# A change to a kernel

A Trainium2 kernel in raw Bass. Each change is traced through the code before it is run; then its result is given, and at the end why.

## The inputs

From the reference program:

~~~python
kernel_name = 'mk_lm_tower_d1_tok_ids1024_r4_ae537c'
~~~

The reference program's inputs, by name, type and shape:

~~~text
x: int32 [2, 2048]
L0_tok_emb_table: float32 [64, 179]
L0_tok_proj_w: float32 [77, 2112]
L0_tok_proj_b: float32 [77]
L0_tok_window: float32 [64]
L0_attn_Wq: float32 [256, 256]
L0_attn_bq: float32 [256]
L0_attn_Wk: float32 [256, 256]
L0_attn_bk: float32 [256]
L0_attn_Wv: float32 [256, 256]
L0_attn_bv: float32 [256]
L0_ffn_router_w: float32 [256, 8]
L0_ffn_router_b: float32 [8]
L0_ffn_w1: float32 [8, 256, 512]
L0_ffn_b1: float32 [8, 512]
L0_ffn_w2: float32 [8, 512, 256]
L0_ffn_b2: float32 [8, 256]
~~~

## The kernel

This version passes the check below. Parts that the changes do not touch are left out, as marked.

~~~python
from contextlib import ExitStack
import numpy as np
import concourse.bass as bass
from concourse import mybir
ALU = mybir.AluOpType
ACT = mybir.ActivationFunctionType
AX = mybir.AxisListType
F32 = mybir.dt.float32
F16 = mybir.dt.float16
BF16 = mybir.dt.bfloat16
I32 = mybir.dt.int32
P = 128
B, L = 2, 2048
TOK = B * L
V, NF, FR = 64, 33, 33
H, DE = 256, 179
DS = H - DE
NFP = 17
KZ = V + FR + 1
GRP, NG = 512, TOK // 512
NT = TOK // P
TPG = GRP // P
WCTX = 2
WIN = GRP + 2 * WCTX
KEYS = P + 2 * WCTX
HW = WIN // 2
OW = H + 8 + 1
E, FF = 8, 512
CAP = 1280
ST = CAP // P
HS = ST // 2
HALF = HS * P
CH = HALF // 2
NHALF = 2 * E
FT = FF // P
PAIRS0 = 10
PEEL = 3
TC = 8
XR = 4
EXTRA = 384
NV = 5
EPS = 1e-5
DFT_SCALE = 256.0
X_SCALE = 16.0
W_SCALE = 256.0
FRAMES_PER_BANK = 512 // (2 * NFP)
C_DFT = 0
C_IOTA = C_DFT + 4 * NFP
C_PART = C_IOTA + P
C_ID = C_PART + 1
C_TRI = C_ID + P
C_SUM = C_TRI + P
C_ROW97 = C_SUM + (NG // 2) ** 2
# ... lines 54 to 60 stand in the diff
        return
    eng.wait_ge(sem, value)
def wait_apart(eng, sem, value):
    if isinstance(value, int) and value <= 0:
        return
    eng.wait_ge(sem, value)
    if not isinstance(value, int):
        eng.nop(nofuse=True)
def at(ap, i):
    if isinstance(i, int):
# ... lines 71 to 73 left out
def build(nc, ids_frames, ids_win, window, emb, proj_w, proj_b, wq, wk, wv, bqk, bv, wr, br,
          w1, b1, w2, b2, consts, frames_of, masks, out):
    with ExitStack() as ctx:
        def sb(name, shape, dt=F32):
            return ctx.enter_context(nc.sbuf_tensor(name, shape, dt))
        def sem(name):
            return ctx.enter_context(nc.semaphore(name))
        w1s = sb("w1s", [P, 2, E, 2, FF], F16)
        w2s = sb("w2s", [P, 2, E, FT, H], F16)
        b1s = sb("b1s", [P, E, FT])
        b2s = sb("b2s", [2, E, H], F16)
        con = sb("con", [P, NCONST])
        tok_idx = sb("tok_idx", [P, E, ST], I32)
        tok_w = sb("tok_w", [P, E, ST])
        vals = sb("vals", [P, E, NV, NT], BF16)
        pos_lo = sb("pos_lo", [P, E, NT], BF16)
        pos_hi = sb("pos_hi", [P, E, NT], BF16)
        lane_of = sb("lane_of", [P, P, TC], BF16)
# ... lines 92 to 97 stand in the diff
        reg_z = sb("reg_z", [P, 2 * NG * WIN])
        reg_w = sb("reg_w", [P, 2048])
        reg_a = sb("reg_a", [P, 8960])
        reg_p = sb("reg_p", [P, 2 * TPG * H])
        def carve(region, at, parts, dims, dt=F32, first=0):
            size = {F32: 4, I32: 4, F16: 2, BF16: 2}[dt]
            n = int(np.prod(dims))
            words = (n * size + 3) // 4
            ap = region[first:first + parts, at:at + words]
            if dt != F32:
                ap = ap.bitcast(dt)
            if len(dims) > 1:
                names = [f"d{i}" for i in range(len(dims))]
                ap = ap.rearrange(f"p ({' '.join(names)}) -> p {' '.join(names)}",
                                  **{m: d for m, d in zip(names[1:], dims[1:])})
            return ap
# ... lines 114 to 144 left out
        pr = work(P, [TPG, KEYS])
        zm, zm_odd = (carve(reg_a, used - k * TPG * KEYS, KZ, [2, HW]) for k in (1, 2))
        prT = work(P, [GRP])
        prE = work(2 * WCTX, [TPG, 32])
        ut = work(P, [TPG + 1, KZ])
        yT = work(KZ, [GRP])
        inv_std = work(KZ, [2, WIN])
# ... lines 152 to 158 left out
        half_gap = work(P, [TPG])
        var2 = work(P, [TPG])
        seed = work(P, [TPG], I32)
        root_a = work(P, [TPG])
        root_t = work(P, [TPG])
# ... lines 164 to 174 stand in the diff
        posi = carve(reg_a, E * NT * 28 + NT * 12, P, [E, NT], I32)
        wq_s = carve(reg_p, 0, P, [2, H])
        wk_s = carve(reg_p, 512, P, [2, H])
        wv_s = carve(reg_p, 1024, P, [2, H])
        wr_s = sb("wr_s", [P, 2, E])
        ta = sb("ta", [KZ, B, OW])
        tb = sb("tb", [KZ, B, OW])
        tcT = sb("tcT", [P, 2, B, KZ])
        tvT = sb("tvT", [P, 2, B, KZ])
        qT = sb("qT", [P, 2, B, KZ])
        kT = sb("kT", [P, 2, B, KZ])
        ball = sb("ball", [KZ, B, KZ])
        mall = sb("mall", [KZ, B, KZ])
        tmean = sb("tmean", [KZ, 4, B])
        bqk_s = sb("bqk_s", [P, 2, 2])
        br_s = sb("br_s", [P, E])
        win_s = sb("win_s", [P, 1])
        ids_f = carve(reg_h, 7722, P, [B * FR], I32)
        wd = carve(reg_h, 7788, P, [2, 2 * NFP])
# ... lines 194 to 197 left out
        epsr = sb("epsr", [P, 1])
        r16 = sb("r16", [P, NT])
        hout = carve(reg_p, 0, P, [2, TPG, H])
        b2f = carve(reg_p, 0, 2, [E, H])
        bank = [ctx.enter_context(nc.psum_tensor(f"bank{i}", [P, 512], F32)) for i in range(8)]
        bank_s = [bank[0], bank[1]]
        x2_dram = nc.dram_tensor("x2_rows", [TOK, 2 * H], F16, kind="Internal").ap()
        inv_dram = nc.dram_tensor("inv_rows", [NG, WIN], F32, kind="Internal").ap()
# ... lines 206 to 217 left out
        v_done, v_chain, tb_centred, b_done, b_ready = (sem(n) for n in (
            "v_done", "v_chain", "tb_centred", "b_done", "b_ready"))
        tvT_done, tvT_ready, lr_done, tabs_ready = (sem(n) for n in (
            "tvT_done", "tvT_ready", "lr_done", "tabs_ready"))
        z_ready, mz_done, zm_ready, zm_used, sd_ready, rinv_ready, inv_landed, one_landed = (sem(n) for n in (
# ... lines 223 to 234 left out
        rt_chain, logits_ready, exps_ready, counts_ready, ranks_done, vals_ready = (sem(n) for n in (
            "rt_chain", "logits_ready", "exps_ready", "counts_ready", "ranks_done", "vals_ready"))
        eqs_ready, rhs_ready, tab_done, tab_copied, tab_chain, table_ready = (sem(n) for n in (
# ... lines 238 to 240 left out
        y_done, y_ready, b2_hi, b2_ready, misc_ready = (sem(n) for n in (
# ... lines 242 to 248 left out
        part_f = con[:, C_PART:C_PART + 1]
# ... lines 250 to 252 left out
        def load_stage(eng, n):
            src, k = ((w1_v, 2), (w2_v, FT))[n % 2]
# ... lines 255 to 260 left out
        def _(sp):
# ... lines 262 to 264 left out
            sp.dma_start(con[:, :], consts).then_inc(ld_con, 16)
# ... lines 266 to 269 left out
            for dst, src in ((wq_s, wq), (wk_s, wk), (wv_s, wv), (wr_s[:, :, :], wr)):
                sp.dma_start(dst, src.rearrange("(k p) n -> p k n", p=P)).then_inc(ld_proj, 16)
            sp.dma_start(bqk_s[:, :, :], bqk).then_inc(ld_proj, 16)
            sp.dma_start(bv_s, bv).then_inc(ld_proj, 16)
            sp.dma_start(br_s[:, :], br.partition_broadcast(P)).then_inc(ld_proj, 16)
# ... lines 275 to 291 left out
            def spread_inverse(g):
                wait(sp, u_ready, 2 * (g - 1))
                wait(sp, inv_landed, 16 * g)
                src = inv_dram[g:g + 1, :] if isinstance(g, int) else inv_dram[bass.ds(g, 1), :]
                dst = inv_std[0:KZ - 1, g % 2, :] if isinstance(g, int) else \
                    inv_std[0:KZ - 1, bass.ds(g % 2, 1), :].rearrange("p o w -> p (o w)")
                sp.dma_start(dst, src.partition_broadcast(KZ - 1)).then_inc(inv_landed, 16)
# ... lines 299 to 327 left out
        def _(pool):
            nc.gpsimd.memset(ta[:, :, :], 0.0).then_inc(t_zero, 1)
            nc.gpsimd.memset(tb[:, :, :], 0.0).then_inc(t_zero, 1)
            nc.gpsimd.memset(sixteen[:, :], X_SCALE).then_inc(t_zero, 1)
            def pair_low(n):
                dst = (w1s, w2s)[n % 2]
                pool.wait_ge(pair_hi, n + 1)
                nc.gpsimd.tensor_tensor(dst[:, 1, n // 2, :, :].rearrange("p k c -> p (k c)"), stage[n],
                                        dst[:, 0, n // 2, :, :].rearrange("p k c -> p (k c)"),
                                        ALU.subtract).then_inc(stage_free, 1)
            def inverse(g):
# ... lines 339 to 341 left out
                for it in range(3):
                    if it:
                        pool.wait_ge(newton, k)
                    nc.gpsimd.tensor_tensor(root_t, r, r, ALU.mult).then_inc(newton, 1)
                    pool.wait_ge(newton, k + 1)
                    nc.gpsimd.tensor_tensor(root_t, root_t, var2, ALU.mult).then_inc(newton, 1)
                    pool.wait_ge(newton, k + 2)
                    nc.gpsimd.tensor_scalar(root_t, root_t, -0.5, 1.5, ALU.mult, ALU.add).then_inc(newton, 1)
                    pool.wait_ge(newton, k + 3)
                    nc.gpsimd.tensor_tensor(root_a, r, root_t, ALU.mult).then_inc(newton, 1)
# ... lines 352 to 354 left out
                dst = r16[:, TPG * g:TPG * (g + 1)] if isinstance(g, int) else r16[:, bass.ds(TPG * g, TPG)]
                nc.gpsimd.tensor_tensor(dst, root_a, sixteen[:, :], ALU.mult).then_inc(newton, 1)
            def residual(g, j):
                pool.wait_ge(hc_ready, (g + 1) * TPG)
                wait(pool, hout_sent[j], 8 * (g - j))
                for t in range(TPG):
                    row = at(hc, g * TPG + t)
                    nc.gpsimd.tensor_tensor(hout[:, j, t, :], row[:, 0:H],
                                            row[:, OW - 1:OW].to_broadcast([P, H]), ALU.add).then_inc(hout_ready, 1)
# ... lines 364 to 373 left out
            for n in range(TPG * (NG - 2), NT):
# ... lines 375 to 378 left out
                nc.gpsimd.tensor_scalar(low_tmp, hc[:, n, 0:H], r16[:, n:n + 1], None,
                                        ALU.mult).then_inc(low_chain, 1)
                pool.wait_ge(low_chain, k + 1)
                nc.gpsimd.tensor_tensor(row[:, H:2 * H], low_tmp, row[:, 0:H],
                                        ALU.subtract).then_inc(x_lo, 1)
# ... lines 384 to 398 left out
            def scatter(e, h, count):
# ... lines 400 to 407 left out
                for s in range(HS):
                    wait_apart(pool, y_ready, HS * k + s + 1)
                    nc.gpsimd.indirect_dma_start(
                        out=out.rearrange("t p c -> (t p) c"),
                        out_offset=bass.IndirectOffsetOnAxis(ap=sidx[:, h, s:s + 1], axis=0),
                        in_=y[:, h, s, :], in_offset=None, compute_op=ALU.add).then_inc(scattered[h], 16)
# ... lines 414 to 419 left out
            def step(i, more):
                base = 4 + 4 * i
                scatter(i, 0, base + 1)
                if more:
                    gather(i + 2, 0)
                    send_gather(0, base + 2)
                    gather(i + 2, 1)
                    send_gather(1, base + 3)
                scatter(i, 1, base + (4 if more else 2))
# ... lines 429 to 438 left out
        def _(act):
            for b in range(B):
                act.wait_ge(t_zero, 1)
                act.dma_start(ta[0:V, b, 0:DE], emb).then_inc(ld_emb, 16)
# ... lines 443 to 474 left out
            nc.scalar.activation(ball[:, :, :].rearrange("p b k -> p (b k)"), bank[4][0:KZ, 0:B * KZ],
                                 ACT.Copy, scale=H ** -0.5).then_inc(b_ready, 1)
            for half in range(2):
# ... lines 478 to 481 left out
                for hf in range(2):
                    nc.scalar.activation(sd[:, hf, :], bank[2 + hf][0:NG // 2, 0:HW], ACT.Sqrt, scale=1.0 / H,
                                         bias=epsr[0:NG // 2, 0:1]).then_inc(sd_ready, 1)
# ... lines 485 to 554 left out
            act.wait_ge(logits_ready, 1)
# ... lines 556 to 564 left out
            def gelus(e, par):
                for f in range(FT):
                    for c in range(2):
# ... lines 568 to 572 left out
                        nc.scalar.activation(gel[:, c, :], bank[2 + c][:, 0:CH], ACT.Gelu, bias=bias,
                                             scale=1.0 / (X_SCALE * W_SCALE)).then_inc(gelu_done, 1)
            def weighted(e, par, more):
# ... lines 576 to 578 left out
                for s in range(HS):
# ... lines 580 to 582 left out
                    col = HS * par + s
# ... lines 584 to 591 left out
            def step(i, more):
                gelus(i, 1)
                weighted(i, 0, more)
                if more:
                    gelus(i + 1, 0)
                weighted(i, 1, more)
# ... lines 598 to 602 left out
        def _(dve):
            chain = {}
            def then(ins, s):
                chain[id(s)] = chain.get(id(s), 0) + 1
                ins.then_inc(s, 1)
                dve.wait_ge(s, chain[id(s)])
# ... lines 609 to 611 left out
            then(nc.vector.tensor_scalar(wdf, con[:, C_DFT:C_DFT + 4 * NFP], win_s[:, 0:1], DFT_SCALE,
                                         ALU.mult, ALU.mult), wd_chain)
            then(nc.vector.tensor_copy(wd_hi.rearrange("p a b -> p (a b)"), wdf), wd_chain)
            nc.vector.tensor_copy(wd16[0:V, :, :], wd_hi[0:V, :, :]).then_inc(wd_ready, 1)
            nc.vector.tensor_tensor(wd16[V:P, :, :], wd[V:P, :, :], wd_hi[V:P, :, :],
                                    ALU.subtract).then_inc(wd_ready, 1)
            for first, n in chunks:
                nc.vector.tensor_tensor(
                    onehot[:, first:first + n, :],
                    ids_f[:, first:first + n].unsqueeze(2).to_broadcast([P, n, V]),
                    con[:, C_IOTA:C_IOTA + V].unsqueeze(1).to_broadcast([P, n, V]),
                    ALU.is_equal).then_inc(oh_ready, 1)
            dve.wait_ge(ld_win, 16)
            nc.vector.tensor_scalar(zall[0:V, :, :].rearrange("p g w -> p (g w)"),
                                    ids.rearrange("p g w -> p (g w)"), part_f[0:V, :], None,
                                    ALU.is_equal).then_inc(z_ready, 1)
            nc.vector.memset(epsr[:, :], EPS).then_inc(misc_ready, 1)
            nc.vector.memset(ones16[:, :], X_SCALE).then_inc(misc_ready, 1)
            nc.vector.tensor_copy(lane_of[:, :, :], iota_f.unsqueeze(2).to_broadcast([P, P, TC])
                                  ).then_inc(misc_ready, 1)
# ... lines 632 to 637 stand in the diff
            nc.vector.tensor_scalar(sq_floor, m2.rearrange("p f j -> p (f j)"), 1e-30, None,
                                    ALU.max).then_inc(m2_done, 1)
            dve.wait_ge(root_done, 1)
            nc.vector.scalar_tensor_tensor(mag.rearrange("p j f -> p f j"), m2, 0.0, root, ALU.is_gt,
                                           ALU.mult).then_inc(mag_done, 1)
# ... lines 643 to 646 left out
            then(nc.vector.tensor_tensor(ta[V:V + FR, :, DE:H],
                                         bank[1][V:V + FR, 0:B * DS].rearrange("p (b d) -> p b d", b=B),
                                         pbs[V:V + FR, :].unsqueeze(1).to_broadcast([FR, B, DS]),
                                         ALU.add), t_chain)
            def centre(tab_ap, src, m, chain_sem, done):
                then(nc.vector.tensor_reduce(tmean[:, m, :], src, AX.X, ALU.add), chain_sem)
                then(nc.vector.tensor_scalar(tmean[:, m + 1, :], tmean[:, m, :], 1.0 / H, None,
                                             ALU.mult), chain_sem)
                nc.vector.tensor_tensor(tab_ap[:, :, 0:H], src,
                                        tmean[:, m + 1, :].unsqueeze(2).to_broadcast([KZ, B, H]),
                                        ALU.subtract).then_inc(done, 1)
                nc.vector.tensor_copy(tab_ap[:, :, OW - 1], tmean[:, m + 1, :]).then_inc(done, 1)
# ... lines 659 to 664 left out
            for n, dst in enumerate((qT, kT)):
                nc.vector.tensor_copy(dst[:, :, :, KZ - 1],
                                      bqk_s[:, n, :].unsqueeze(2).to_broadcast([P, 2, B])).then_inc(qk_ready, 1)
            dve.wait_ge(ld_zc, 16)
            def times_z(g):
# ... lines 670 to 673 left out
                for hf in range(2):
                    nc.vector.tensor_tensor(to[:, hf, :], bank[bk + hf][0:KZ, 0:HW],
                                            zall[:, g, hf * HW:(hf + 1) * HW], ALU.mult).then_inc(zm_ready, 1)
            def invert(half):
                dve.wait_ge(sd_ready, 2 * (half + 1))
                wait(dve, rows_sent, 16 * half)
                nc.vector.reciprocal(rinv.rearrange("p h w -> p (h w)"),
                                     sd.rearrange("p h w -> p (h w)")).then_inc(rinv_ready, 1)
            times_z(0)
            dve.wait_ge(v_done, 1)
            centre(tb, bank[5][0:KZ, :].rearrange("p (b c) -> p b c", b=B), 2, v_chain, tb_centred)
            for g in range(1, 6):
                times_z(g)
            invert(0)
            dve.wait_ge(tvT_done, 1)
            nc.vector.tensor_copy(tvT[:, :, :, :].rearrange("p k b z -> p (k b z)"),
# ... lines 690 to 701 stand in the diff
                nc.vector.tensor_copy(bcur, at(ball, g // (NG // B))).then_inc(u_ready, 1)
                dve.wait_ge(one_landed, 16)
                dve.wait_ge(inv_landed, 16 * (g + 1))
                nc.vector.tensor_tensor(u, at(zall, g), at(inv_std, g % 2), ALU.mult).then_inc(u_ready, 1)
            def scores(g):
# ... lines 707 to 709 left out
                for hf in range(2):
                    nc.vector.tensor_tensor(sm[:, 2 * hf:2 * hf + 2, :],
                                            bank_s[hf][:, 0:2 * KEYS].rearrange("p (t k) -> p t k", t=2),
                                            m[:, 2 * hf:2 * hf + 2, :], ALU.add).then_inc(masked, 1)
                dve.wait_ge(masked, 2 * (g + 1))
                nc.vector.tensor_reduce(mx, sm, AX.X, ALU.max).then_inc(max_ready, 1)
                dve.wait_ge(max_ready, g + 1)
                nc.vector.tensor_scalar(nmx, mx, -1.0, None, ALU.mult).then_inc(nmax_ready, 1)
            def probs(g):
                dve.wait_ge(exp_done, TPG * (g + 1))
                nc.vector.reciprocal(prec, psum_row).then_inc(rec_ready, 1)
                dve.wait_ge(rec_ready, g + 1)
                nc.vector.tensor_tensor(pr, pr, prec.unsqueeze(2).to_broadcast([P, TPG, KEYS]),
                                        ALU.mult).then_inc(probs_ready, 1)
            def queries(g):
                wait(dve, o_done, TPG * g)
                nc.vector.tensor_copy(zq, at(zall, g)[:, WCTX:WCTX + GRP]).then_inc(zq_ready, 1)
# ... lines 727 to 733 left out
            def variance(g):
# ... lines 735 to 738 left out
                nc.vector.tensor_tensor(var2, stats[:, :, 2], stats[:, :, 5], ALU.add).then_inc(var_chain, 1)
                dve.wait_ge(var_chain, 4 * g + 2)
                nc.vector.scalar_tensor_tensor(half_gap, half_gap, H / 4.0, half_gap, ALU.mult,
                                               ALU.mult).then_inc(var_chain, 1)
                dve.wait_ge(var_chain, 4 * g + 3)
                nc.vector.tensor_tensor(var2, var2, half_gap, ALU.add).then_inc(var_chain, 1)
                dve.wait_ge(var_chain, 4 * g + 4)
                nc.vector.tensor_scalar(var2, var2, 1.0 / H, EPS, ALU.mult, ALU.add).then_inc(var_chain2, 1)
                dve.wait_ge(var_chain2, g + 1)
                nc.vector.tensor_scalar(seed, var2.bitcast(I32), -0.5, float(0x5f3759df), ALU.mult,
                                        ALU.add).then_inc(seed_ready, 1)
            def rows_low(g, tiles):
                for t in tiles:
# ... lines 752 to 755 left out
                    nc.vector.scalar_tensor_tensor(row[:, H:2 * H], at(hc, n)[:, 0:H], scale, row[:, 0:H],
                                                   ALU.mult, ALU.subtract).then_inc(x_lo, 1)
            def attend(g):
                num = isinstance(g, int)
                more, more2, low = not num or g + 1 < NG, not num or g + 2 < NG, not num or g >= 2
# ... lines 761 to 764 left out
                if low:
                    rows_low(g - 2, (0, 1))
                if more:
                    probs(g + 1)
                spreads(g)
                variance(g)
                if more:
                    queries(g + 1)
# ... lines 773 to 778 stand in the diff
            queries(0)
            probs(0)
            for g in range(PEEL):
                attend(g)
            with dve.Fori(PEEL, NG - 2) as g:
                attend(g)
            attend(NG - 2)
            attend(NG - 1)
            dve.wait_ge(newton, 13 * NG)
            def et(v):
# ... lines 789 to 857 stand in the diff
                    return ap[:, one, :].rearrange("p o a -> p (o a)")
                return ap[:, one, :, :].rearrange("p o a b -> p (o a) b")
            def spread(e):
                wait(dve, tab_done, e)
# ... lines 862 to 873 stand in the diff
                                      bank[6][:, 0:NV * ST]).then_inc(tab_copied, 1)
                dve.wait_ge(tab_copied, e + 1)
                stt(of(tok_idx[:, :, :], e), tab[:, 1, :], float(P), tab[:, 0, :], ALU.mult, ALU.add
                    ).then_inc(tab_chain, 1)
                tt(tab[:, 2, :], tab[:, 2, :], tab[:, 3, :], ALU.add).then_inc(tab_chain, 1)
                dve.wait_ge(tab_chain, 3 * e + 2)
                tt(tab[:, 2, :], tab[:, 2, :], tab[:, 4, :], ALU.add).then_inc(tab_chain, 1)
                dve.wait_ge(tab_chain, 3 * e + 3)
                ts(of(tok_w[:, :, :], e), tab[:, 2, :], 1.0 / (X_SCALE * W_SCALE), None, ALU.mult
# ... lines 883 to 889 left out
            then(ts(notp[:, :], con[0:2, C_PART:C_PART + 1], -1.0, 1.0, ALU.mult, ALU.add), b2_hi)
            then(ts(b2f[:, :, :], b2f[:, :, :], W_SCALE, None, ALU.mult), b2_hi)
# ... lines 892 to 894 left out
            stt(b2s[:, :, :].rearrange("p e c -> p (e c)"), b2s[:, :, :].rearrange("p e c -> p (e c)"),
                notp[:, 0:1], b2f[:, :, :].rearrange("p e c -> p (e c)"), ALU.mult,
                ALU.add).then_inc(b2_ready, 1)
            def pairs(e, par):
                for f in range(FT):
                    for c in range(2):
# ... lines 901 to 905 left out
                        ts(hT[:, par, 0, f, cols], gel[:, c, :], X_SCALE, None, ALU.mult).then_inc(hi_ready, 1)
                        dve.wait_ge(hi_ready, n + 1)
                        stt(hT[:, par, 1, f, cols], gel[:, c, :], X_SCALE, hT[:, par, 0, f, cols],
                            ALU.mult, ALU.subtract).then_inc(lo_ready, 1)
            def step(i, more, tables):
                pairs(i, 1)
                if tables:
                    spread(i + 2)
                if more:
                    pairs(i + 1, 0)
                if tables:
                    table(i + 2)
# ... lines 918 to 924 left out
        def _(pe):
            mm = nc.tensor.matmul
            pe.wait_ge(wd_ready, 2)
            for c, (first, n) in enumerate(chunks):
                pe.wait_ge(oh_ready, c + 1)
                for f in range(n):
                    for par in range(2):
                        last = mm(dft_bank[c][64 * par:64 * par + 64, f * 2 * NFP:(f + 1) * 2 * NFP],
                                  onehot[:, first + f, :], wd16[:, par, :], start=True, stop=True)
                last.then_inc(dft_done, 1)
            pe.wait_ge(mag_done, 1)
            pe.wait_ge(ld_pw, 32)
            for b in range(B):
                for j in range(NFP):
                    kk = P if j < NFP - 1 else V
                    last = mm(bank[1][V:V + FR, b * DS:(b + 1) * DS], mag[0:kk, j, b * FR:(b + 1) * FR],
                              pw[0:kk, j, :], start=(j == 0), stop=(j == NFP - 1))
            last.then_inc(enc_done, 1)
            pe.wait_ge(ta_centred, 2)
            for kt in range(2):
                for b in range(B):
                    at_ = (kt * B + b) * KZ
                    last = nc.tensor.transpose(bank[4][:, at_:at_ + KZ], ta[:, b, kt * P:(kt + 1) * P],
                                               ident[0:KZ, 0:KZ])
            last.then_inc(tcT_done, 1)
            pe.wait_ge(tcT_ready, 1)
            for b in range(B):
                for kt in range(2):
                    last = mm(bank[5][0:KZ, b * KZ:(b + 1) * KZ], tcT[:, kt, b, :], tcT[:, kt, b, :],
                              start=(kt == 0), stop=(kt == 1))
            last.then_inc(m_done, 1)
            pe.wait_ge(ld_proj, 16 * 7)
            for w_s, bk, done in ((wq_s, bank[6], q_done), (wk_s, bank[7], k_done)):
                for j in range(2):
                    for kt in range(2):
                        last = mm(bk[:, j * B * KZ:(j + 1) * B * KZ], w_s[:, kt, j * P:(j + 1) * P],
                                  tcT[:, kt, :, :].rearrange("p b z -> p (b z)"), start=(kt == 0), stop=(kt == 1))
                last.then_inc(done, 1)
            def mz(g):
# ... lines 964 to 969 left out
                for hf in range(2):
                    last = mm(bank[bk + hf][0:KZ, 0:HW], mall[:, g // (NG // B), :],
                              zall[:, g, hf * HW:(hf + 1) * HW], start=True, stop=True)
                last.then_inc(mz_done, 1)
            mz(0)
            for b in range(B):
# ... lines 976 to 978 left out
                last = mm(bank[5][0:KZ, b * H:(b + 1) * H], con[0:1, C_ROW97:C_ROW97 + KZ], bv_s[0:1, :],
                          start=False, stop=True)
            last.then_inc(v_done, 1)
            pe.wait_ge(qk_ready, 2)
            mz(1)
            for b in range(B):
                for j in range(2):
                    last = mm(bank[4][0:KZ, b * KZ:(b + 1) * KZ], qT[:, j, b, :], kT[:, j, b, :],
                              start=(j == 0), stop=(j == 1))
            last.then_inc(b_done, 1)
            half = NG // 2
            for g in range(NG):
                pe.wait_ge(zm_ready, 2 * (g + 1))
                if g == half:
                    pe.wait_ge(sd_ready, 2)
                for hf in range(2):
                    at_ = C_SUM + (g % half) * half
                    last = mm(bank[2 + hf][0:half, 0:HW], con[0:KZ, at_:at_ + half],
                              (zm, zm_odd)[g % 2][:, hf, :], start=(g % half == 0), stop=(g % half == half - 1))
                last.then_inc(zm_used, 1)
                if g + 2 < NG:
                    mz(g + 2)
                if g == 1:
                    pe.wait_ge(tb_centred, 2)
                    for kt in range(2):
                        for b in range(B):
                            at_ = (kt * B + b) * KZ
                            last = nc.tensor.transpose(bank[5][:, at_:at_ + KZ], tb[:, b, kt * P:(kt + 1) * P],
# ... lines 1007 to 1018 stand in the diff
                pe.wait_ge(u_ready, 2 * (g + 1))
                wait(pe, g_ready, g)
                mm(bank[4][0:KZ, :], bcur, u[:, WCTX:WCTX + GRP], start=True, stop=True).then_inc(g_done, 1)
            def scores(g):
                pe.wait_ge(g_ready, g + 1)
                wait(pe, masked, 2 * g)
                for t in range(TPG):
                    last = mm(bank_s[t // 2][:, (t % 2) * KEYS:(t % 2 + 1) * KEYS], gT[:, t * P:(t + 1) * P],
                              u[:, t * P:t * P + KEYS], start=True, stop=True)
                last.then_inc(s_done, 1)
                wait(pe, ut_ready, 2 * g)
                for t in range(TPG):
                    nc.tensor.transpose(bank[5][:, t * KZ:(t + 1) * KZ], u[:, t * P:(t + 1) * P],
                                        ident[0:KZ, 0:KZ])
                nc.tensor.transpose(bank[5][0:2 * WCTX, TPG * KZ:(TPG + 1) * KZ], u[:, GRP:WIN],
# ... lines 1034 to 1039 stand in the diff
                    nc.tensor.transpose(bank[3][:, t * P:(t + 1) * P], pr[:, t, 0:P], ident)
                    last = nc.tensor.transpose(bank[7][0:2 * WCTX, EXTRA + t * 32:EXTRA + (t + 1) * 32],
                                               pr[P - 32:P, t, P:KEYS], ident[P - 32:P, P - 32:P])
                last.then_inc(pt_done, 1)
            def mix(g):
# ... lines 1045 to 1047 left out
                for t in range(TPG):
                    mm(bank[2][0:KZ, t * P:(t + 1) * P], ut[:, t, :], prT[:, t * P:(t + 1) * P],
                       start=True, stop=False)
                    last = mm(bank[2][0:KZ, (t + 1) * P - 32:(t + 1) * P], ut[0:2 * WCTX, t + 1, :],
                              prE[:, t, :], start=False, stop=True)
                last.then_inc(mix_done, 1)
            def residual(g):
                pe.wait_ge(mix_ready, g + 1)
                pe.wait_ge(zq_ready, g + 1)
                ta_b, tb_b = at(ta, g // (NG // B)), at(tb, g // (NG // B))
                for t in range(TPG):
                    wait(pe, hc_ready, TPG * g + t - 1)
                    mm(bank[6 + t % 2][:, 0:OW], zq[:, t * P:(t + 1) * P], ta_b, start=True, stop=False)
                    mm(bank[6 + t % 2][:, 0:OW], yT[:, t * P:(t + 1) * P], tb_b, start=False,
                       stop=True).then_inc(o_done, 1)
            def attend(g):
                num = isinstance(g, int)
                more, more2 = not num or g + 1 < NG, not num or g + 2 < NG
                mix(g)
                if more:
                    scores(g + 1)
                residual(g)
                if more:
# ... lines 1071 to 1077 stand in the diff
            table_times_u(1)
            for g in range(PEEL):
                attend(g)
            with pe.Fori(PEEL, NG - 2) as g:
# ... lines 1082 to 1095 stand in the diff
            pe.wait_ge(vals_ready, 3)
            table(0)
            table(1)
            def rows_T(k, par, tiles=range(HS)):
                for s in tiles:
# ... lines 1101 to 1104 left out
                    for c in range(4):
                        last = nc.tensor.transpose(tx[:, c * P:(c + 1) * P], xg[:, par, s, c * P:(c + 1) * P],
                                                   ident16[:, :])
                    last.then_inc(xt_done, 1)
            def w_cols(w_s, part, e, kt, c0, n):
                if isinstance(e, int):
                    return w_s[:, part, e, kt, c0:c0 + n]
                return w_s[:, part, bass.ds(e, 1), kt, c0:c0 + n].rearrange("p o c -> p (o c)")
            def layer1(e, par):
                k = 2 * e + par
                pe.wait_ge(xt_ready, HS * (k + 1))
                for f in range(FT):
                    for c in range(2):
                        wait(pe, gelu_done, 8 * k + 2 * f + c - 1)
                        for kt in range(2):
                            for wp, xp in ((0, 0), (0, 1), (1, 0)):
                                last = mm(bank[2 + c][:, 0:CH], w_cols(w1s, wp, e, kt, f * P, P),
                                          xT[:, par, 2 * xp + kt, c * CH:(c + 1) * CH],
                                          start=(kt == 0 and wp == 0 and xp == 0), stop=(kt == 1 and wp == 1))
                        last.then_inc(l1_done, 1)
            def layer2(e, par, more):
                k = 2 * e + par
                pe.wait_ge(lo_ready, 8 * (k + 1))
                for s in range(HS):
# ... lines 1129 to 1132 left out
                    for f in range(FT):
                        for hp, wp in ((0, 0), (0, 1), (1, 0)):
                            mm(bk, hT[:, par, hp, f, s * P:(s + 1) * P], w_cols(w2s, wp, e, f, 0, H),
                               start=(f == 0 and hp == 0 and wp == 0), stop=False)
                    b2_e = b2s[:, e, :] if isinstance(e, int) else \
# ... lines 1138 to 1144 stand in the diff
            pe.wait_ge(b2_ready, 1)
            def step(i, more, tables):
                layer1(i, 1)
                layer2(i, 0, more)
                if more:
                    layer1(i + 1, 0)
                if tables:
                    table(i + 2)
                layer2(i, 1, more)
            step(0, True, True)
            with pe.Fori(1, E - 2) as i:
                step(i, True, True)
            step(E - 2, True, False)
            step(E - 1, False, False)
def constants():
    con = np.zeros((P, NCONST), np.float32)
    n = np.arange(V)
    dft = np.zeros((V, 2, 2, NFP), np.float64)
    for par in range(2):
        for j in range(NFP):
            f = 2 * j + par
            if f < NF:
                turn = (f * n) % V
                dft[:, par, 0, j] = np.cos(2 * np.pi * turn / V)
                dft[:, par, 1, j] = np.where(turn % (V // 2) == 0, 0.0, -np.sin(2 * np.pi * turn / V))
                dft[:, par, 0, j] = np.where(turn % (V // 2) == V // 4, 0.0, dft[:, par, 0, j])
    con[:, C_DFT:C_DFT + 4 * NFP] = np.tile(dft.reshape(V, -1), (2, 1))
# ... lines 1172 to 1184 stand in the diff
    i0 = np.floor(coord).astype(np.int64)
    i1 = np.minimum(i0 + 1, FR - 1)
    w = (coord - i0).astype(np.float32)
    z = np.zeros((FR, L), np.float32)
    np.add.at(z, (i0, t), np.float32(1.0) - w)
    np.add.at(z, (i1, t), w)
    frames_of = np.zeros((FR + 1, NG, WIN), np.float32)
    frames_of[FR] = 1.0
    masks = np.full((P, NG // B, TPG, KEYS), -1e30, np.float32)
    for g in range(NG):
        first = (g % (NG // B)) * GRP - WCTX
        for c in range(WIN):
# ... lines 1197 to 1205 left out
def kernel(**inputs):
# ... lines 1207 to 1221 left out
    con, frames_of, masks = constants()
# ... lines 1223 to 1237 left out
~~~

## The check

Each version is built for the chip and then run in the instruction-level simulator with its race detector on. The run must end, and the outputs must be finite and agree with the reference within bounds. A version can fail by a data race, a semaphore race, a deadlock, NaN or inf, wrong values, a read of memory that it has not written, or a refusal by the build. The simulator fills memory that was never written with NaN and refuses most reads of bytes that still belong to an earlier tile.

## Change 1, to the kernel above

~~~diff
--- before.py
+++ after.py
@@ -54,7 +54,7 @@
 C_TILE = C_ROW97 + KZ
 C_TOK = C_TILE + NT
 C_RESET = C_TOK + NT
-C_PREF = C_RESET + NT
+C_PREF = C_RESET + E * NT
 NCONST = C_PREF + E
 def wait(eng, sem, value):
     if isinstance(value, int) and value <= 0:
@@ -92,6 +92,8 @@
         slot_of = sb("slot_of", [P, ST, NT], BF16)
         ident16 = sb("ident16", [P, P], F16)
         notp = sb("notp", [2, 1])
+        tri_b = sb("tri_b", [P, P], BF16)
+        ones_b = sb("ones_b", [P, P], BF16)
         ones16 = sb("ones16", [2, P], F16)
         sixteen = sb("sixteen", [P, TPG])
         reg_h = sb("reg_h", [P, NT * OW])
@@ -164,11 +166,9 @@
         stats = work(P, [TPG, 6])
         low_tmp = work(P, [H])
         assert used <= 8960
-        rt = [carve(reg_a, E * NT * i, P, [E, NT]) for i in range(16)]
-        rv = [carve(reg_a, E * NT * 16 + NT * i, P, [NT]) for i in range(12)]
+        rt = [carve(reg_a, E * NT * i, P, [E, NT]) for i in range(14)]
+        rv = [carve(reg_a, E * NT * 16 + NT * i, P, [NT]) for i in range(11)]
         count_b = carve(reg_a, E * NT * 17 + NT * 12, P, [E, NT], BF16)
-        tri_b = carve(reg_a, E * NT * 18 + NT * 12, P, [P], BF16)
-        ones_b = carve(reg_a, E * NT * 19 + NT * 12, P, [P], BF16)
         eqs = carve(reg_a, E * NT * 20 + NT * 12, P, [ST, NT], BF16)
         rhs_t = carve(reg_a, E * NT * 22 + NT * 12, P, [NV, ST, NT], BF16)
         tab = carve(reg_a, E * NT * 26 + NT * 12, P, [NV, ST])
@@ -632,6 +632,12 @@
             nc.vector.tensor_copy(slot_of[:, :, :], con[:, C_IOTA:C_IOTA + ST].unsqueeze(2).to_broadcast([P, ST, NT])
                                   ).then_inc(misc_ready, 1)
             nc.vector.tensor_copy(ident16[:, :], ident).then_inc(misc_ready, 1)
+            nc.vector.tensor_copy(tri_b[:, :], con[:, C_TRI:C_TRI + P]).then_inc(misc_ready, 1)
+            nc.vector.memset(ones_b[:, :], 1.0).then_inc(misc_ready, 1)
+            nc.vector.tensor_copy(vals[:, :, 0, :], part_f.unsqueeze(1).to_broadcast([P, E, NT])
+                                  ).then_inc(vals_ready, 1)
+            nc.vector.tensor_copy(vals[:, :, 1, :], con[:, C_TILE:C_TILE + NT].unsqueeze(1).to_broadcast([P, E, NT])
+                                  ).then_inc(vals_ready, 1)
             dve.wait_ge(sq_done, len(chunks))
             nc.vector.tensor_tensor(m2, sq[:, :, 0, :], sq[:, :, 1, :], ALU.add).then_inc(m2_done, 1)
             dve.wait_ge(m2_done, 1)
@@ -690,12 +696,6 @@
                                   bank[5][:, 0:2 * B * KZ]).then_inc(tvT_ready, 1)
             times_z(6)
             times_z(7)
-            dve.wait_ge(lr_done, 1)
-            for n, dst in enumerate((ta, tb)):
-                nc.vector.tensor_copy(dst[:, :, H:H + E],
-                                      bank[4][0:KZ, n * B * E:(n + 1) * B * E].rearrange(
-                                          "p (b e) -> p b e", b=B)).then_inc(tabs_ready, 1)
-            invert(1)
             def normed(g):
                 dve.wait_ge(b_ready, 1)
                 wait(dve, ut_done, g)
@@ -773,6 +773,12 @@
                 if low:
                     rows_low(g - 2, (2, 3))
             normed(0)
+            dve.wait_ge(lr_done, 1)
+            for n, dst in enumerate((ta, tb)):
+                nc.vector.tensor_copy(dst[:, :, H:H + E],
+                                      bank[3][0:KZ, n * B * E:(n + 1) * B * E].rearrange(
+                                          "p (b e) -> p b e", b=B)).then_inc(tabs_ready, 1)
+            invert(1)
             dve.wait_ge(ld_mask, 16)
             scores(0)
             normed(1)
@@ -789,69 +795,102 @@
                 return v.unsqueeze(1).to_broadcast([P, E, NT])
             def te(a):
                 return a.rearrange("p e t -> p t e")
-            def full(col):
-                return con[:, col:col + NT].unsqueeze(1).to_broadcast([P, E, NT])
+            steps = [0]
+            def step(ins):
+                ins.then_inc(rt_chain, 1)
+                steps[0] += 1
+                return steps[0]
             tt, ts, red = nc.vector.tensor_tensor, nc.vector.tensor_scalar, nc.vector.tensor_reduce
-            stt = nc.vector.scalar_tensor_tensor
+            stt, copy = nc.vector.scalar_tensor_tensor, nc.vector.tensor_copy
             pref = con[:, C_PREF:C_PREF + E].unsqueeze(2).to_broadcast([P, E, NT])
+            half_tok = con[:, C_TOK:C_TOK + NT].unsqueeze(1).to_broadcast([P, E, NT])
             raw = hc[:, :, H:H + E].rearrange("p t e -> p e t")
-            lg, ex, prb, c1, oh1, p2, c2, oh2, wt, cnt, ta_, tb_, incl, rank, alt, tmp = rt
-            vm, vs, vr, m1, k1, m2_, k2, den, rden, wa, wb, spare = rv
-            then(stt(lg, raw, 1.0 / X_SCALE, et(r16[:, :]), ALU.mult, ALU.mult), rt_chain)
-            then(tt(lg, lg, br_s[:, :].unsqueeze(2).to_broadcast([P, E, NT]), ALU.add), rt_chain)
-            then(red(vm, te(lg), AX.X, ALU.max), rt_chain)
+            (lg, ex, c1, oh1, p2, c2, oh2, wt_a, wt_b, sgn, incl, rank, mid, gap) = rt
+            (vm, vs, vr, k1, m2_, k2, p2_, den, rden, wa, wb) = rv
+            done = step(stt(lg, raw, 1.0 / X_SCALE, et(r16[:, :]), ALU.mult, ALU.mult))
+            dve.wait_ge(rt_chain, done)
+            done = step(tt(lg, lg, br_s[:, :].unsqueeze(2).to_broadcast([P, E, NT]), ALU.add))
+            dve.wait_ge(rt_chain, done)
+            done = step(red(vm, te(lg), AX.X, ALU.max))
+            dve.wait_ge(rt_chain, done)
             tt(lg, lg, et(vm), ALU.subtract).then_inc(logits_ready, 1)
+            dve.wait_ge(logits_ready, 1)
+            done = step(stt(c1, lg, 0.0, pref, ALU.is_ge, ALU.mult))
+            dve.wait_ge(rt_chain, done)
+            done = step(red(k1, te(c1), AX.X, ALU.max))
+            dve.wait_ge(rt_chain, done)
+            done = step(tt(oh1, c1, et(k1), ALU.is_equal))
+            dve.wait_ge(rt_chain, done)
             dve.wait_ge(exps_ready, 1)
-            then(red(vs, te(ex), AX.X, ALU.add), rt_chain)
-            then(nc.vector.reciprocal(vr, vs), rt_chain)
-            then(tt(prb, ex, et(vr), ALU.mult), rt_chain)
-            def top(probs_ap, m, c, k, oh):
-                then(red(m, te(probs_ap), AX.X, ALU.max), rt_chain)
-                then(tt(c, probs_ap, et(m), ALU.is_equal), rt_chain)
-                then(tt(c, c, pref, ALU.mult), rt_chain)
-                then(red(k, te(c), AX.X, ALU.max), rt_chain)
-                then(tt(oh, c, et(k), ALU.is_equal), rt_chain)
-            top(prb, m1, c1, k1, oh1)
-            then(stt(p2, oh1, -2.0, prb, ALU.mult, ALU.add), rt_chain)
-            top(p2, m2_, c2, k2, oh2)
-            then(tt(den, m1, m2_, ALU.add), rt_chain)
-            then(ts(den, den, 1e-9, None, ALU.max), rt_chain)
-            then(nc.vector.reciprocal(rden, den), rt_chain)
-            then(tt(wa, m1, rden, ALU.mult), rt_chain)
-            then(tt(wb, m2_, rden, ALU.mult), rt_chain)
-            then(tt(cnt, oh1, oh2, ALU.add), rt_chain)
-            nc.vector.tensor_copy(count_b, cnt).then_inc(counts_ready, 1)
-            nc.vector.tensor_copy(tri_b, con[:, C_TRI:C_TRI + P]).then_inc(counts_ready, 1)
-            nc.vector.memset(ones_b, 1.0).then_inc(counts_ready, 1)
-            then(tt(wt, oh1, et(wa), ALU.mult), rt_chain)
-            then(tt(tmp, oh2, et(wb), ALU.mult), rt_chain)
-            then(tt(wt, wt, tmp, ALU.add), rt_chain)
-            nc.vector.tensor_copy(vals[:, :, 0, :], part_f.unsqueeze(1).to_broadcast([P, E, NT])
-                                  ).then_inc(vals_ready, 1)
-            nc.vector.tensor_copy(vals[:, :, 1, :], full(C_TILE)).then_inc(vals_ready, 1)
-            then(nc.vector.tensor_copy(vals[:, :, 2, :], wt), rt_chain)
-            then(tt(wt, wt, vals[:, :, 2, :], ALU.subtract), rt_chain)
-            then(nc.vector.tensor_copy(vals[:, :, 3, :], wt), rt_chain)
-            tt(vals[:, :, 4, :], wt, vals[:, :, 3, :], ALU.subtract).then_inc(vals_ready, 1)
+            done = step(stt(p2, oh1, -2.0, ex, ALU.mult, ALU.add))
+            sum_done = step(red(vs, te(ex), AX.X, ALU.add))
+            dve.wait_ge(rt_chain, done)
+            m2_done_ = step(red(m2_, te(p2), AX.X, ALU.max))
+            dve.wait_ge(rt_chain, sum_done)
+            vr_done = step(nc.vector.reciprocal(vr, vs))
+            dve.wait_ge(rt_chain, m2_done_)
+            done = step(tt(c2, p2, et(m2_), ALU.is_equal))
+            dve.wait_ge(rt_chain, vr_done)
+            p2_done = step(tt(p2_, m2_, vr, ALU.mult))
+            dve.wait_ge(rt_chain, done)
+            done = step(tt(c2, c2, pref, ALU.mult))
+            dve.wait_ge(rt_chain, p2_done)
+            den_done = step(tt(den, vr, p2_, ALU.add))
+            dve.wait_ge(rt_chain, done)
+            done = step(red(k2, te(c2), AX.X, ALU.max))
+            dve.wait_ge(rt_chain, den_done)
+            den_done = step(ts(den, den, 1e-9, None, ALU.max))
+            dve.wait_ge(rt_chain, done)
+            done = step(tt(oh2, c2, et(k2), ALU.is_equal))
+            dve.wait_ge(rt_chain, den_done)
+            rden_done = step(nc.vector.reciprocal(rden, den))
+            dve.wait_ge(rt_chain, done)
+            tt(count_b, oh1, oh2, ALU.add).then_inc(counts_ready, 1)
+            dve.wait_ge(rt_chain, rden_done)
+            step(tt(wa, vr, rden, ALU.mult))
+            wb_done = step(tt(wb, p2_, rden, ALU.mult))
+            both_done = step(tt(sgn, oh1, oh2, ALU.add))
+            dve.wait_ge(rt_chain, wb_done)
+            step(tt(wt_a, oh1, et(wa), ALU.mult))
+            wt_done = step(tt(wt_b, oh2, et(wb), ALU.mult))
+            dve.wait_ge(rt_chain, both_done)
+            sgn_done = step(ts(sgn, sgn, 2.0, -1.0, ALU.mult, ALU.add))
+            dve.wait_ge(rt_chain, wt_done)
+            wt_done = step(tt(wt_a, wt_a, wt_b, ALU.add))
             dve.wait_ge(ranks_done, 1)
             per_tile = bank[0][:, 0:E * NT]
-            before = bank[0][:, E * NT:2 * E * NT].rearrange("p (e t) -> p e t", e=E)
-            then(nc.vector.tensor_copy(ta_, full(C_RESET)), rt_chain)
-            then(nc.vector.tensor_tensor_scan(incl.rearrange("p e t -> p (e t)"),
-                                              ta_.rearrange("p e t -> p (e t)"), per_tile, 0.0,
-                                              ALU.mult, ALU.add), rt_chain)
-            then(tt(rank, incl, per_tile.rearrange("p (e t) -> p e t", e=E), ALU.subtract), rt_chain)
-            then(tt(rank, rank, before, ALU.add), rt_chain)
-            then(tt(alt, full(C_TOK), rank, ALU.subtract), rt_chain)
-            then(tt(alt, alt, incl[:, :, NT - 1:NT].to_broadcast([P, E, NT]), ALU.add), rt_chain)
-            then(tt(tmp, rank, alt, ALU.subtract), rt_chain)
-            then(tt(tmp, tmp, cnt, ALU.mult), rt_chain)
-            then(tt(posi, alt, tmp, ALU.add), rt_chain)
-            low = tb_.bitcast(I32)
-            then(ts(low, posi, P - 1, None, ALU.bitwise_and), rt_chain)
-            then(ts(posi, posi, 7, None, ALU.arith_shift_right), rt_chain)
-            then(nc.vector.tensor_copy(pos_lo[:, :, :], low), rt_chain)
-            then(nc.vector.tensor_copy(pos_hi[:, :, :], posi), rt_chain)
+            not_before = bank[0][:, E * NT:2 * E * NT].rearrange("p (e t) -> p e t", e=E)
+            incl_done = step(nc.vector.tensor_tensor_scan(incl.rearrange("p e t -> p (e t)"),
+                                                          con[:, C_RESET:C_RESET + E * NT], per_tile, 0.0,
+                                                          ALU.mult, ALU.add))
+            dve.wait_ge(rt_chain, wt_done)
+            w_done = step(copy(vals[:, :, 2, :], wt_a))
+            dve.wait_ge(rt_chain, incl_done)
+            rank_done = step(tt(rank, incl, not_before, ALU.add))
+            mid_done = step(stt(mid, incl[:, :, NT - 1:NT].to_broadcast([P, E, NT]), 0.5, half_tok,
+                                ALU.mult, ALU.add))
+            dve.wait_ge(rt_chain, w_done)
+            w_done = step(tt(wt_a, wt_a, vals[:, :, 2, :], ALU.subtract))
+            dve.wait_ge(rt_chain, mid_done)
+            gap_done = step(tt(gap, rank, mid, ALU.subtract))
+            dve.wait_ge(rt_chain, w_done)
+            w_done = step(copy(vals[:, :, 3, :], wt_a))
+            dve.wait_ge(rt_chain, gap_done)
+            gap_done = step(tt(gap, gap, sgn, ALU.mult))
+            dve.wait_ge(rt_chain, w_done)
+            tt(vals[:, :, 4, :], wt_a, vals[:, :, 3, :], ALU.subtract).then_inc(vals_ready, 1)
+            dve.wait_ge(rt_chain, gap_done)
+            done = step(tt(posi, mid, gap, ALU.add))
+            dve.wait_ge(rt_chain, done)
+            low, high = rank.bitcast(I32), gap.bitcast(I32)
+            low_done = step(ts(low, posi, P - 1, None, ALU.bitwise_and))
+            high_done = step(ts(high, posi, 7, None, ALU.arith_shift_right))
+            dve.wait_ge(rt_chain, low_done)
+            step(copy(pos_lo[:, :, :], low))
+            dve.wait_ge(rt_chain, high_done)
+            done = step(copy(pos_hi[:, :, :], high))
+            dve.wait_ge(rt_chain, done)
+            dve.wait_ge(vals_ready, 3)
             def of(ap, e):
                 one = slice(e, e + 1) if isinstance(e, int) else bass.ds(e, 1)
                 if len(ap.shape) == 3:
@@ -862,12 +901,12 @@
                 lo_e, hi_e = of(pos_lo[:, :, :], e), of(pos_hi[:, :, :], e)
                 tt(eqs, hi_e.unsqueeze(1).to_broadcast([P, ST, NT]), slot_of[:, :, :],
                    ALU.is_equal).then_inc(eqs_ready, 1)
+                dve.wait_ge(eqs_ready, e + 1)
+                tt(rhs_t, of(vals[:, :, :, :], e).unsqueeze(2).to_broadcast([P, NV, ST, NT]),
+                   eqs.unsqueeze(1).to_broadcast([P, NV, ST, NT]), ALU.mult).then_inc(rhs_ready, 1)
                 for c in range(0, NT, TC):
                     tt(oh_lo[:, :, c:c + TC], lane_of[:, :, :],
                        lo_e[:, c:c + TC].unsqueeze(1).to_broadcast([P, P, TC]), ALU.is_equal).then_inc(rhs_ready, 1)
-                dve.wait_ge(eqs_ready, e + 1)
-                tt(rhs_t, of(vals[:, :, :, :], e).unsqueeze(2).to_broadcast([P, NV, ST, NT]),
-                   eqs.unsqueeze(1).to_broadcast([P, NV, ST, NT]), ALU.mult).then_inc(rhs_ready, 1)
             def table(e):
                 dve.wait_ge(tab_done, e + 1)
                 nc.vector.tensor_copy(tab.rearrange("p v s -> p (v s)"),
@@ -1007,12 +1046,12 @@
                                                        ident[0:KZ, 0:KZ])
                     last.then_inc(tvT_done, 1)
             pe.wait_ge(tvT_ready, 1)
-            pe.wait_ge(b_ready, 1)
+            pe.wait_ge(sd_ready, 4)
             for n, src in enumerate((tcT, tvT)):
                 for b in range(B):
                     at_ = (n * B + b) * E
                     for kt in range(2):
-                        last = mm(bank[4][0:KZ, at_:at_ + E], src[:, kt, b, :], wr_s[:, kt, :],
+                        last = mm(bank[3][0:KZ, at_:at_ + E], src[:, kt, b, :], wr_s[:, kt, :],
                                   start=(kt == 0), stop=(kt == 1))
             last.then_inc(lr_done, 1)
             def table_times_u(g):
@@ -1034,6 +1073,8 @@
                                     ident[0:KZ, 0:KZ]).then_inc(ut_done, 1)
             def turn_probs(g):
                 pe.wait_ge(probs_ready, g + 1)
+                if isinstance(g, int) and g == 0:
+                    pe.wait_ge(tabs_ready, 2)
                 wait(pe, prT_ready, 2 * g)
                 wait(pe, hc_ready, TPG * g)
                 for t in range(TPG):
@@ -1071,7 +1112,6 @@
                     turn_probs(g + 1)
                 if more2:
                     table_times_u(g + 2)
-            pe.wait_ge(tabs_ready, 2)
             table_times_u(0)
             scores(0)
             turn_probs(0)
@@ -1082,14 +1122,16 @@
                 attend(g)
             attend(NG - 2)
             attend(NG - 1)
-            pe.wait_ge(counts_ready, 3)
+            pe.wait_ge(counts_ready, 1)
+            pe.wait_ge(misc_ready, 7)
             cb = count_b.rearrange("p e t -> p (e t)")
-            mm(bank[0][:, 0:E * NT], ones_b, cb, start=True, stop=True)
-            mm(bank[0][:, E * NT:2 * E * NT], tri_b, cb, start=True, stop=True).then_inc(ranks_done, 1)
+            mm(bank[0][:, 0:E * NT], ones_b[:, :], cb, start=True, stop=True)
+            mm(bank[0][:, E * NT:2 * E * NT], tri_b[:, :], cb, start=True, stop=True).then_inc(ranks_done, 1)
             def table(e):
-                pe.wait_ge(rhs_ready, (NT // TC + 1) * (e + 1))
                 wait(pe, tab_copied, e)
                 for t in range(NT):
+                    if t % TC == 0:
+                        pe.wait_ge(rhs_ready, (NT // TC + 1) * e + 2 + t // TC)
                     last = mm(bank[6][:, 0:NV * ST], oh_lo[:, :, t],
                               rhs_t.rearrange("p v s t -> p (v s) t")[:, :, t], start=(t == 0), stop=(t == NT - 1))
                 last.then_inc(tab_done, 1)
@@ -1138,7 +1180,7 @@
                         b2s[:, bass.ds(e, 1), :].rearrange("p o c -> p (o c)")
                     mm(bk, ones16[:, :], b2_e, start=False, stop=True).then_inc(y_done, 1)
             pe.wait_ge(stage_free, 2 * E)
-            pe.wait_ge(misc_ready, 5)
+            pe.wait_ge(misc_ready, 7)
             rows_T(0, 0)
             layer1(0, 0)
             rows_T(1, 1)
@@ -1172,13 +1214,13 @@
     con[:, C_IOTA:C_IOTA + P] = np.arange(P)
     con[:, C_PART] = np.arange(P)
     con[:, C_ID:C_ID + P] = np.eye(P)
-    con[:, C_TRI:C_TRI + P] = np.triu(np.ones((P, P)), 1)
+    con[:, C_TRI:C_TRI + P] = np.triu(np.ones((P, P)), 1) - 1.0
     for g in range(NG // 2):
         con[:, C_SUM + g * (NG // 2) + g] = 1.0
     con[0, C_ROW97 + KZ - 1] = 1.0
     con[:, C_TILE:C_TILE + NT] = np.arange(NT)
-    con[:, C_TOK:C_TOK + NT] = np.arange(NT) * P + np.arange(P)[:, None]
-    con[:, C_RESET:C_RESET + NT] = np.arange(NT) > 0
+    con[:, C_TOK:C_TOK + NT] = (np.arange(NT) * P + np.arange(P)[:, None]) / 2
+    con[:, C_RESET:C_RESET + E * NT] = np.arange(E * NT) % NT > 0
     con[:, C_PREF:C_PREF + E] = E - np.arange(E)
     t = np.arange(L)
     coord = np.clip((t + 0.5) * (FR / L) - 0.5, 0.0, FR - 1.0)
~~~

### Trace

1. The hunks, in order.
   - Constants: C_RESET widens from NT=32 to E*NT=256 columns; C_PREF and NCONST move with it.
   - SBUF: `tri_b`, `ones_b` become own tensors [P,P] BF16. The old carves go; `rt` shrinks 16→14, `rv` 12→11.
   - DVE prologue: tri_b and ones_b writes (misc_ready +2); vals 0 and 1 written early (vals_ready +2).
   - DVE: the lr_done copy and `invert(1)` move after `normed(0)`; source bank[4]→bank[3].
   - DVE routing is rewritten with `step` on rt_chain.
   - DVE `spread`: rhs_t is written before the oh_lo chunks.
   - PE: lr matmuls go to bank[3] after sd_ready 4; the tabs_ready wait moves into turn_probs(0); counts_ready 3→1 plus misc_ready 7; `table` waits per chunk; later misc_ready 5→7.
   - Host constants: TRI minus 1, TOK halved, RESET tiled.

2. Space. `con` grows 224*4 = 896 bytes per partition; tri_b and ones_b add 256 each. Total 1408 bytes. The total cannot be formed from the printed lines (stage, y, xg are hidden), and the growth is small.

3. vals early write. Is `vals` clobbered? It is an `sb` tensor, not carved, so nothing aliases it. Con is loaded: ld_con is waited before the earlier use `con[:, C_DFT...]` in the same queue. vals_ready: two early plus `vals[:, :, 4, :]` gives 3; PE waits 3, and DVE now waits 3 before spread. All increments come from DVE. Values 0..127 and 0..31 are exact in bf16.

4. misc_ready count. Printed increments: epsr, ones16, lane_of, slot_of, ident16 = 5, agreeing with the old wait of 5. Now 7. Waits on smaller counts, if there are any, keep order, since new increments come last. All come from one in-order engine.

5. Carves of reg_a. E*NT=256. rt: 14*256=3584 words; rv at 4096..4448; count_b at 4352+384=4736; eqs at 5120+384. Does rv (11*32=352, ending 4448) overlap count_b? No. posi at 28*256+384=7552. The routing starts after `dve.wait_ge(newton, 13 * NG)`. Before, rt covered 0..4096 and now a subset, so attend-time aliases are no wider; but timing matters: rt[0] lg written at the same point as before. tri_b's old region is unused. In the old order the tail engines (pool's `low_tmp` at the end of reg_a, act evacuations) might still be using reg_a; low_tmp lies near the end of the used region (<=8960), where oh_lo or posi might lie. Posi at 7552..7808 was written before also, though the new chain is shorter. Is low_tmp, used by pool for n from 24 to 31, ordered against posi? Only semaphores could order it; low_tmp position depends on hidden carves. Old code's rows for the tail on Pool were not waited for in the printed DVE lines either, so a race would not depend on chain length: the detector is about ordering, not timing.

6. Name unpack. rt has 14 elements; names: lg, ex, c1, oh1, p2, c2, oh2, wt_a, wt_b, sgn, incl, rank, mid, gap = 14. rv: vm, vs, vr, k1, m2_, k2, p2_, den, rden, wa, wb = 11. ACT's exp, in hidden lines, reads logits and writes exps via rt[0], rt[1] presumably; lg and ex keep indices 0 and 1. If exps overlapped c1's read of lg: both read lg, harmless if ACT writes ex only. `step` is redefined later in DVE by `def step(i, more, tables)`, after all routing uses; `done` is an int local; `then` still works on b2_hi. `copy` shadows nothing printed. `m2_done_` is distinct from the semaphore m2_done; but `den_done`, `sum_done`, `vr_done`, `p2_done`, `w_done`, `rank_done`, `mid_done`, `gap_done`, `wb_done` are locals. Do any assign a name used earlier as a semaphore in the same function? Semaphores printed include v_done, b_done, tvT_done, lr_done, mz_done, tab_done, ranks_done, y_done, exp_done, o_done, sq_done, m2_done, root_done, mag_done. `step(...)` results never assign one of those or any other printed semaphore, so no unbound local arises. `both_done`, `wt_done`, `low_done`, `high_done`, `incl_done`, `sgn_done`, `rden_done` are not among them. `low` within attend is its own local. `copy`, `high`, `mid` are fresh. `steps` likewise; the inner `done` parameter of `centre` is its own scope.

7. Routing dependency walk. rt_chain starts at 0: 1 lg, 2 lg, 3 vm, each waited. logits 1 waited; c1=4, k1=5, oh1=6 waited. exps. p2=7, vs=8; wait 7 (done); m2_=9; wait 8; vr=10; wait 9; c2=11; wait 10; p2_=12; wait 11; c2*pref=13; wait 12; den=14; wait 13; k2=15; wait 14; den max=16; wait 15; oh2=17; wait 16; rden=18; wait 17; count_b; wait 18; wa=19, wb=20, sgn=21; wait 20 (covers 19, in-order on one queue); wt_a=22, wt_b=23; wait 21; sgn=24; wait 23; wt_a add=25. scan=26; wait 25; vals2=27; wait 26; rank=28, mid=29; wait 27; wt_a sub=30; wait 29 (rank 28 covered); gap=31; wait 30; vals3=32; wait 31; gap*sgn=33 (sgn 24 covered by a wait ≥26); wait 32; vals4; wait 33; posi=34; wait; low=35, high=36. low writes rank's bytes, whose reader gap=31 was waited; high writes gap's bytes, read by posi=34, waited. Does every producer have a wait? yes. Does each wait on a smaller number have only one meaning while several are in flight? Increments are from one FIFO engine.

8. Arithmetic. Top-1: old equality of prob with max; new lg>=0 after max subtraction; same. exp(0)=1 so m1=vr: p1 = 1/vs. p2 = ex-2*oh1: the top gets -1, below all others. m2_*vr = second prob. den, weights match. Ties in ex but not lg are a rounding matter. count_b writes bf16 0/1 exactly. sgn=2*cnt-1: ±1.

9. Position. tri-1: entries [k,m] are 0 for k<m, else -1. Matmul gives -(sum over k>=m) = before - per_tile. So rank = incl + not_before = incl - per_tile + before, as before. mid = 0.5*total + tok/2. alt = tok - rank + total. For selected: posi = mid + (rank-mid) = rank. Unselected: mid-(rank-mid) = 2mid - rank = total+tok-rank = alt. Halves up to 4095.5 exact in fp32, and the product is exact. bf16 holds tri entries -1 and 0. In `mid`, in0 is a stride-zero broadcast of incl: legal. `scan` reads con RESET as in0 and PSUM as in1: one PSUM input, as before. `rank` has one PSUM input. Old `tmp` multiply by cnt is replaced consistently.

10. posi I32 output from fp32, then bitwise ops with int outputs: high written as I32 bitcast of gap, as low was of tb_. Shapes [P,E,NT] after bitcast of a rearranged AP: the removed `tb_.bitcast(I32)` had the same shape.

11. C_RESET scan: RESET index i%32>0 resets at each expert; matches the old broadcast.

12. Bank 3 for lr. Bank 3 columns 0..31 for KZ=98 partitions. Prior users: sums for half 1, hf=1 into bank[2+1], read by ACT Sqrt as sd_ready 4. PE waits 4. Could sd_ready 4 deadlock? ACT second-half Sqrt writes `sd`, which invert(0) must have read (rinv_ready 1): invert(0) is before tvT on DVE, no dependency on lr. The group for half 1 needs zm_ready through g=7, times_z(7) on DVE before normed(0). Good. The bank 3 next writer is turn_probs(0), gated by tabs_ready 2. Bank 3 could also be mz's? `bank[bk + hf]` with hidden bk; mz users were all consumed via zm_ready 16 before.

13. Does PE proceed without tabs_ready? table_times_u(0) writes bank[4] with u_ready 2. Old bank[4] contents: b_done read by ACT as b_ready. The removed `pe.wait_ge(b_ready, 1)` gone: bcur comes after DVE's b_ready wait in normed, and u_ready 2 is awaited by PE, so bank[4] is read first transitively. bank[4] earlier tcT also older.

14. scores(0) writes bank_s 0,1 and transposes write bank[5]: tvT in bank[5] read before tvT_ready. mz banks are drained.

15. DVE deadlock question: normed(0) waits inv_landed 16 and one_landed before invert(1). Does spread_inverse(0) depend on rinv half 1? SP's hidden row stores order: `wait(dve, rows_sent, 16*half)` suggests a store per half; inv_landed from `inverse rows` landing. If SP stored both halves before spread_inverse(0), normed(0) would wait for inv_landed, SP for rinv_ready 2, and invert(1) sits behind normed(0): a cycle. The diff changes no SP line. 
    Sense of the hidden part: half 0's sums cover g=0..3 and `spread_inverse(0)` needs only row 0, and `rows_sent, 16 * half` shows stores made per half. The deciding SP lines 275–291 are left out; no printed line places the second store ahead of spread 0.

16. normed(0) now runs before the wait on sd_ready 4, so are its writes ordered against late readers of zm? `zm, zm_odd` sit at `used - k*528`, over pr and the 528 words before it. pr is written only after scores. sm is written in `scores(0)`, after lr_done, which follows PE's last zm read on its in-order matmuls. u and bcur are carved on hidden lines. inv_std is not in the 1056-word span: it follows ut and yT, carved after pr.

17. `spread`/`table`. Per e there are 1+4=5 rhs increments. e=0: PE waits 2 at t=0 (rhs_t and chunk 0), 3 at t=8, 4 at 16, 5 at 24. e=1: 7..10. e=7: 37..40, total 40. rhs_t precedes the chunks on VectorE's FIFO, so 5e+2 implies both. Overwrite for e+1 waits tab_done, PE's last matmul. eqs is waited before rhs_t. Inside Fori, e is an expression times 5, as the old wait was.

18. Ranks matmul: bank[0] two groups, each start=True on columns 0–255 and 256–511; each is a single matmul, so the second's clearing of bits harms nothing, as the Trainium skill's PSUM page explains: bits are cleared, not data. ones_b and tri_b are covered by misc_ready 7, count_b by counts_ready 1, whose DVE position follows all reads of bank 0 by scores.

19. Forecast. The chain, counts, algebra and bank 3 reuse all close. The riskiest new access is the lr matmul into bank[3], closed by `pe.wait_ge(sd_ready, 4)` before and `pe.wait_ge(tabs_ready, 2)` after. The remaining doubt is normed(0) ahead of invert(1), which would hang only under an unseen SP order. A pass is expected.

Verdict before the run: it passes the check (chance of passing: 76 in 100).

### Result

The version was refused by the build.

~~~text
AssertionError: ran out of SBUF while allocating tensor win_s (dt.float32[128, 1]); need 4B, have 0B (base=229344, top=229344)
  line 1277, in kernel: build(nc, *aps, out)
  line 191, in build: win_s = sb("win_s", [P, 1])
  line 78, in sb: return ctx.enter_context(nc.sbuf_tensor(name, shape, dt))
~~~

## Trying a fix

The allocator stops at `win_s`, which needs 4B and has 0B because base and top are both 229344. It is the tensor that meets the end, not the one that grew. Change 1 adds 224 float32 columns to `con` through `C_RESET + E * NT`, 896 bytes per partition, and 256 each for `tri_b` and `ones_b`: 1408 in all. Step 2 counted this but took it as small. `epsr` and `r16` still follow, another 132 bytes, with lines 194 to 197 unseen. Returning all 1408 restores the old total without guessing the slack. `pos_lo` and `pos_hi` are unwritten until after `ranks_done`, so they can hold both matrices from the prologue on. The reset pattern fits the words of the dropped sixteenth `rt` tile.

~~~diff
--- before.py
+++ after.py
@@ -55,5 +55,5 @@
 C_TOK = C_TILE + NT
 C_RESET = C_TOK + NT
-C_PREF = C_RESET + E * NT
+C_PREF = C_RESET + NT
 NCONST = C_PREF + E
 def wait(eng, sem, value):
@@ -93,6 +93,6 @@
         ident16 = sb("ident16", [P, P], F16)
         notp = sb("notp", [2, 1])
-        tri_b = sb("tri_b", [P, P], BF16)
-        ones_b = sb("ones_b", [P, P], BF16)
+        tri_b = pos_lo[:, 0:P // NT, :].rearrange("p e t -> p (e t)")
+        ones_b = pos_hi[:, 0:P // NT, :].rearrange("p e t -> p (e t)")
         ones16 = sb("ones16", [2, P], F16)
         sixteen = sb("sixteen", [P, TPG])
@@ -168,4 +168,5 @@
         assert used <= 8960
         rt = [carve(reg_a, E * NT * i, P, [E, NT]) for i in range(14)]
+        reset = carve(reg_a, E * NT * 15, P, [E, NT])
         rv = [carve(reg_a, E * NT * 16 + NT * i, P, [NT]) for i in range(11)]
         count_b = carve(reg_a, E * NT * 17 + NT * 12, P, [E, NT], BF16)
@@ -847,4 +848,5 @@
             dve.wait_ge(rt_chain, done)
             tt(count_b, oh1, oh2, ALU.add).then_inc(counts_ready, 1)
+            step(copy(reset, con[:, C_RESET:C_RESET + NT].unsqueeze(1).to_broadcast([P, E, NT])))
             dve.wait_ge(rt_chain, rden_done)
             step(tt(wa, vr, rden, ALU.mult))
@@ -862,5 +864,5 @@
             not_before = bank[0][:, E * NT:2 * E * NT].rearrange("p (e t) -> p e t", e=E)
             incl_done = step(nc.vector.tensor_tensor_scan(incl.rearrange("p e t -> p (e t)"),
-                                                          con[:, C_RESET:C_RESET + E * NT], per_tile, 0.0,
+                                                          reset.rearrange("p e t -> p (e t)"), per_tile, 0.0,
                                                           ALU.mult, ALU.add))
             dve.wait_ge(rt_chain, wt_done)
@@ -1221,5 +1223,5 @@
     con[:, C_TILE:C_TILE + NT] = np.arange(NT)
     con[:, C_TOK:C_TOK + NT] = (np.arange(NT) * P + np.arange(P)[:, None]) / 2
-    con[:, C_RESET:C_RESET + E * NT] = np.arange(E * NT) % NT > 0
+    con[:, C_RESET:C_RESET + NT] = np.arange(NT) > 0
     con[:, C_PREF:C_PREF + E] = E - np.arange(E)
     t = np.arange(L)
~~~

The SBUF total returns to that of the passing kernel. The PE reads the borrowed matrices after `misc_ready` 7, and VectorE overwrites them only after `ranks_done`. The reset copy takes one counted step, covered by the wait on `wb_done` before the scan. Its words, 3840 to 4095, held the old `tmp`, written at a similar point. A second fault may still show, most likely a deadlock from `normed(0)` standing ahead of `invert(1)`. Chance of passing: 77 in 100.

The patched version passed the check.

The run confirms that the patched version builds and passes, and that the feared hang of `normed(0)` ahead of `invert(1)` does not occur; it was not run on a chip. The patch cures the fault. It gives up the tiled `C_RESET` constant for one more VectorE copy on `rt_chain`. That no left-out line touches `pos_lo` or `pos_hi` earlier rests on the run. No run tested a hunk alone.

## Why change 1 failed

The rule is that all SBUF tensors allocated at the same time, with the descriptor scratch, must fit under the allocator's top. It comes from the message and from the Trainium skill's SBUF page, which puts the usable space at about 208 KiB per partition (212,992 bytes). The printed `sb` tensors before `win_s` sum to 212,688 bytes. That is some 300 bytes under the page's approximate figure, so something beyond these sizes, such as the allocator's rounding, must take the rest. Before the change the sum was 1408 bytes smaller, and every tensor fitted. Moving `tri_b` and `ones_b` out of `reg_a` returned nothing, because it stays `[P, 8960]`.

On a chip. The build refuses this version, so no program exists and nothing reaches a chip.

The trace in hindsight. Step 2 went wrong: "The total cannot be formed from the printed lines (stage, y, xg are hidden), and the growth is small." The growth was counted rightly, but its smallness was never compared with the slack. The hidden names were taken as a reason not to count the printed ones.

The printed calls already show most of the total: `w1s` and `w2s` 65,536 bytes together, `reg_h` 33,920, `reg_z` 33,024, `reg_a` 35,840, `reg_w` and `reg_p` 8,192 each. With the small tensors this comes within some 300 bytes of the usable space before `win_s`, so a byte count was called for. It would not have proved the overflow, since `win_s`, `epsr` and `r16` need only 136 bytes. It would have shown that the growth was large against the room left, and that a confident pass was not justified.

Step 5 noted that "tri_b's old region is unused" without drawing the consequence for a region of fixed size. Step 19 named only a hang as the remaining doubt. The patched version keeps that order of `normed(0)` and `invert(1)` and passes, so the doubt of step 15 was not the fault. The chain counts of step 7, the algebra of step 9, the bank 3 ordering of step 12 and the counts of step 17 hold.

To carry over. When a change moves tensors out of a fixed-size carved region into their own SBUF allocations, or widens a constant table, add up every printed allocation against the usable 208 KiB, since the carve gives nothing back unless the region is shrunk. Where some allocations are not printed, a sum close to the limit is a warning even if it still fits.
